# A change to a kernel

A Trainium2 kernel in raw Bass. Each change is traced through the code before it is run; then its result is given, and at the end why.

## The inputs

The reference program's inputs, by name, type and shape:

~~~text
L0_attn_x: float32 [16, 256, 128]
L0_attn_WQ_w: float32 [128, 128]
L0_attn_WQ_b: float32 [128]
L0_attn_WK_w: float32 [128, 128]
L0_attn_WK_b: float32 [128]
L0_attn_WV_w: float32 [128, 128]
L0_attn_WV_b: float32 [128]
L0_attn_Wo_w: float32 [128, 128]
L0_attn_Wo_b: float32 [128]
L0_ffn_router_w: float32 [8, 128]
L0_ffn_w_fc: float32 [8, 128, 512]
L0_ffn_b_fc: float32 [8, 512]
L0_ffn_w_proj: float32 [8, 512, 128]
L0_ffn_b_proj: float32 [8, 128]
L0_c: float32 [16, 128]
L0_wmod: float32 [128, 768]
~~~

## The kernel

This version passes the check below. Parts that the changes do not touch are left out, as marked.

~~~python
from contextlib import ExitStack
import numpy as np
import concourse.bass as bass
from concourse import mybir
F32 = mybir.dt.float32
F32R = mybir.dt.float32r
BF16 = mybir.dt.bfloat16
U32 = mybir.dt.uint32
I32 = mybir.dt.int32
ALU = mybir.AluOpType
ACT = mybir.ActivationFunctionType
AX = mybir.AxisListType.X
B, T, D = 16, 256, 128
HEADS, DK = 16, 8
P = 128
TILES = T // P
GROUPS = HEADS // 4
ROWS = 32
PARTS = 3 * DK
EXPERTS, HID = 8, 512
HC = HID // P
NTILES = B * TILES
EPS = 1e-5
SCALE = float(DK) ** -0.5
MASKED = -1.0e30
FIRST, LAST = 4, 12
assert (LAST - FIRST) % 2 == 0
GROUP_B = (LAST - 2, B - (LAST - 2))
GROUP_TILES = [n * TILES for n in GROUP_B]
GROUP_FROM = [0, GROUP_TILES[0]]
ROW_TILES = [2 * n + EXPERTS - 1 for n in GROUP_TILES]
ROW_FROM = [0, ROW_TILES[0]]
ALL_ROW_TILES = sum(ROW_TILES)
RING = 6
ROUNDS = ALL_ROW_TILES // RING
assert ALL_ROW_TILES % RING == 0
FIRST_ROUNDS = (ROW_TILES[0] - 1) // RING
PAIR = 2
assert GROUP_B[0] == PAIR * (ROUNDS - FIRST_ROUNDS - 1)
ROW = D + 2
SKIPPED = 1 << 20
ROUTE_LEN = EXPERTS + EXPERTS * EXPERTS + NTILES + ALL_ROW_TILES
RANKS_AT = 64
ROUTE_STEPS = 16
STAGE = HID + HC + D
class Step:
    def __init__(self, t, i=None, u=0):
        self.t, self.i, self.u = t, i, u
    def has(self, d):
        return 0 <= self.t + d < B
    def value(self, d, per, n):
        first = (self.t + d) * per + n
        if self.i is None:
            return first
        return self.i * (2 * per) + first
    def wait(self, eng, sem, d, per, n):
        if self.t + d >= 0:
            eng.wait_ge(sem, self.value(d, per, n))
    def slot_wait(self, eng, sems, d):
        b = self.t + d
        n = 16 * (b // 2 + 1)
        eng.wait_ge(sems[b % 2], n if self.i is None else self.i * 16 + n)
    def hold(self, eng, sem, d, per, n, passed):
        if self.t + d >= 0:
            eng.wait_ge(sem, self.value(d, per, n))
            if self.i is not None:
                eng.sem_inc(passed, 1)
# ... lines 68 to 84 left out
def steps(eng, emit):
    for t in range(-1, FIRST):
        emit(Step(t))
    with eng.Fori(0, (LAST - FIRST) // 2) as i:
        for u in range(2):
            emit(Step(FIRST + u, i, u))
    for t in range(LAST, B + 2):
        emit(Step(t))
USES = {
# ... lines 94 to 104 left out
MISC = [use for slot in sorted(USES) for use in USES[slot]]
RESIDUAL_AT, QKV_AT, NORMALISE_AT = 7, (7, 8), 10
TILES_AT = max(slot for slot in USES for name, _ in USES[slot] if name == "heads1") + 1
TILES_IN = HEADS - TILES_AT
LONE = 4
SEARCH, MARK, RANK, PLACE = (TILES_IN + n for n in range(4))
assert PLACE + 2 < LONE * RING
SORT_PARTS = (0, 4, 6, 12, 16, 18, 24, 28, 30, 36, 38, 40, 40, 40, 40, 40)
assert SORT_PARTS[-1] == 2 * GROUP_TILES[0]
MAX_AT = {5: (0, 1,), 6: (2, 3,), 7: (4, 5,), 8: (6, 7,), 9: (8, 9,), 10: (10, 11,), 11: (12, 13,), 12: (14, 15,)}
BANK = {name: n % 2 for n, (name, _) in enumerate(MISC)}
def before(name, s):
    at = [n for n, (x, _) in enumerate(MISC) if x == name][0]
    bank = at % 2
    for back in range(0, 3):
        for n in range(len(MISC) - 1, -1, -1):
            if n % 2 != bank or (back == 0 and n >= at):
                continue
            x, d = MISC[n]
            if 0 <= s.t - back + d < B:
                return x, d - back
    return None
def block_program(nc, x, c_t, wmod, wqkv, bqkv, wo, bo, router, w_fc, b_fc, w_proj, b_proj,
                  cos, sin, ident, causal, route, places, blank, out):
    with ExitStack() as ctx:
        def sb(name, shape, dt=F32):
            return ctx.enter_context(nc.sbuf_tensor(name, shape, dt))
        def psum(name):
            return ctx.enter_context(nc.psum_tensor(name, [P, 512], F32))
        def sem(name):
            return ctx.enter_context(nc.semaphore(name))
        def parted(name, shapes):
            sizes = [int(np.prod(shape)) for shape in shapes]
            whole = sb(name, [P, sum(sizes)])
            parts, at = [], 0
            for shape, size in zip(shapes, sizes):
                dims = [f"x{n}" for n in range(len(shape))]
                kw = {d: v for d, v in zip(dims[1:], shape[1:])}
                parts.append(whole[:, at:at + size].rearrange(f"p ({' '.join(dims)}) -> p {' '.join(dims)}", **kw))
                at += size
            return whole, parts
        early_a, (cos_s, rope_a, rope_b, roped) = parted("early_a", [(TILES, 256)] * 4)
        early_b, (sin_s, proj_b, proj_g, z, z2, x1_now, h2_now) = parted(
            "early_b", [(TILES, 256)] + [(TILES, D)] * 5 + [(T,)])
        ident_s = sb("ident_s", [P, P])
        ident_b = sb("ident_b", [P, P], BF16)
        causal_s = sb("causal_s", [P, 2, P])
        mask_q = sb("mask_q", [P, 2, P], BF16)
        wqkv_s = sb("wqkv_s", [P, 384])
        bqkv_s = sb("bqkv_s", [P, 384])
        wo_s = sb("wo_s", [P, P])
        bo_s = sb("bo_s", [P, P])
        router_s = sb("router_s", [P, EXPERTS])
        wfc_s = sb("wfc_s", [P, EXPERTS, STAGE])
        wproj_s = sb("wproj_s", [P, EXPERTS, HC, P])
        route_s = sb("route_s", [P, ROUTE_LEN])
        places_s = sb("places_s", [P, 2, NTILES], U32)
        blank_s = sb("blank_s", [P, ROW], U32)
        half_s = sb("half_s", [P, TILES])
        c_s = sb("c_s", [P, B])
        c_exp = sb("c_exp", [P, B])
        c_den = sb("c_den", [P, B])
        c_sig = sb("c_sig", [P, B])
        c_silu = sb("c_silu", [P, B])
        mod = sb("mod", [P, B, 4])
        gate_sign = sb("gate_sign", [B, 2 * D])
        gate_neg = sb("gate_neg", [B, 2 * D])
        gate_size = sb("gate_size", [B, 2 * D])
        gate_row = sb("gate_row", [B, 4 * D])
        gates = sb("gates", [P, B, 4 * D])
        x_in = [sb(f"x_in{n}", [P, TILES, D]) for n in range(2)]
        stats = sb("stats", [P, TILES, 6])
# ... lines 177 to 187 left out
        k_stack = [k_stacks[:, n] for n in range(2)]
        maxima = sb("maxima", [P, TILES, HEADS])
        qm_stack = sb("qm_stack", [P, GROUPS, T], F32R)
        probs = sb("probs", [P, 8, 384])
# ... lines 192 to 229 left out
        def over_of(t, size):
            flat = t[:].rearrange("p " + " ".join(f"x{n}" for n in range(len(t.shape) - 1)) + " -> p ("
                                  + " ".join(f"x{n}" for n in range(len(t.shape) - 1)) + ")")
            return flat[:, 0:size]
# ... lines 234 to 254 left out
        ps_max = [psum(f"ps_max{n}") for n in range(3)]
# ... lines 256 to 258 left out
        gate_dram = nc.dram_tensor("gate_rows", [B, 4 * D], F32).ap()
        sorted_dram = nc.dram_tensor("sorted_rows", [ALL_ROW_TILES * P, ROW], F32).ap()
        result_dram = nc.dram_tensor("results", [B * T * 2, D], F32).ap()
# ... lines 262 to 272 left out
        S = {n: sem(n) for n in names}
# ... lines 274 to 296 left out
        def expert_at(i, u):
            v = expert_of[:].rearrange("o (i u) -> o i u", u=RING)
            return v[:, bass.ds(i + u // RING, 1), u % RING]
        def halves(v, m):
            return v.rearrange("p a (g f i) -> p a g f i", f=2, i=4)[:, :, :, m, :]
        def round_of(n):
            return n // RING, n % RING
        @block.sync
        def _(sp):
            for dst, src in ((c_s[:], c_t), (wmod_s, wmod)):
                sp.dma_start(dst, src).then_inc(S["loaded_a"], 16)
            sp.dma_start(x_in[0][:], x_v[0]).then_inc(x_loaded[0], 16)
            sp.dma_start(ident_s[:], ident).then_inc(S["loaded_b"], 16)
            for dst, src in (
                (causal_s[:], causal), (wqkv_s[:], wqkv), (bqkv_s[:], bqkv.broadcast_to([P, 384])),
# ... lines 312 to 314 left out
            def emit(s):
                if s.has(2):
                    s.wait(sp, S["z_done"], 0, 2, 2)
                    sp.dma_start(x_in[s.t % 2][:], s.pick(x_v, 0, 2)).then_inc(x_loaded[s.t % 2], 16)
                if s.has(-1):
                    s.wait(sp, S["x1_done"], -3, 1, 1)
                    sp.dma_start(x_res[(s.t - 1) % 2][:], s.pick(x_v, 0, -1)).then_inc(xres_loaded[(s.t - 1) % 2], 16)
                if s.t == -1:
                    for dst, src in ((wo_s[:], wo), (bo_s[:], bo.broadcast_to([P, D])), (router_s[:], router)):
                        sp.dma_start(dst, src).then_inc(S["loaded_o"], 16)
                    sp.wait_ge(S["gate_done"], 3)
                    sp.dma_start(gate_dram, gate_row[:]).then_inc(S["gate_out"], 16)
                if s.t == 0:
                    sp.wait_ge(S["gate_out"], 16)
                    sp.dma_start(gates[:].rearrange("p b d -> p (b d)"),
                                 gate_dram.rearrange("(o b) d -> o (b d)", o=1).broadcast_to([P, B * 4 * D])
                                 ).then_inc(S["gate_in"], 16)
                if s.t == 1:
                    for dst, src in ((route_s[:], route.broadcast_to([P, ROUTE_LEN])), (places_s[:], places),
                                     (blank_s[:], blank.broadcast_to([P, ROW]))):
                        sp.dma_start(dst, src).then_inc(S["loaded_w"], 16)
                    for dst, src in ((wfc_s[:, :, 0:HID], w_fc), (wfc_s[:, :, HID:HID + HC], b_fc)):
                        sp.dma_start(dst, src).then_inc(S["loaded_c"], 16)
                if s.t == 2:
                    for dst, src in ((wproj_s[:], w_proj), (wfc_s[:, :, HID + HC:], b_proj.broadcast_to([P, EXPERTS, D]))):
                        sp.dma_start(dst, src).then_inc(S["loaded_c"], 16)
                if s.t == 3:
                    sp.wait_ge(S["loaded_w"], 48)
                    sp.dma_start(sorted_dram.rearrange("(p t) r -> p t r", p=P),
                                 blank_s[:].bitcast(F32).rearrange("p (o r) -> p o r", o=1).broadcast_to([P, ALL_ROW_TILES, ROW])
                                 ).then_inc(S["blank_out"], 16)
            steps(sp, emit)
            sorted_v = sorted_dram.rearrange("(i u p) r -> p i u r", u=RING, p=P)
            def load_row(i, u):
                if not isinstance(i, int):
                    sp.wait_ge(y_sent[u], i * 16)
                    sp.sem_inc(S["sp_passed"], 1)
                elif i > 0:
                    sp.wait_ge(y_sent[u], 16 * i)
                sp.dma_start(row_in[u], sorted_v[:, bass.ds(i, 1), u, :].rearrange("p i r -> p (i r)")
                             ).then_inc(row_loaded[u], 16)
            def load_pairs(n):
                if n >= 4:
                    sp.wait_ge(S["y_summed"], PAIR * (n - 3))
                for b in range(PAIR):
                    sp.dma_start(y_pair[n % 4][:, b].rearrange("p a k d -> p a (k d)"), pair_v[:, PAIR * n + b]
                                 ).then_inc(pairs_in[n], 16)
            def store(n):
                sp.wait_ge(S["final_done"], PAIR * (n + 1))
                sp.dma_start(out_v[:, PAIR * n:PAIR * (n + 1)].rearrange("p b a d -> p (b a) d"),
                             x1[:, PAIR * n:PAIR * (n + 1)].rearrange("p b a d -> p (b a) d")).then_inc(S["written"], 16)
# ... lines 366 to 395 left out
        def _(pool):
# ... lines 397 to 407 left out
            def tails(group, k):
                js = slice(GROUP_FROM[group], GROUP_FROM[group] + GROUP_TILES[group])
                nc.gpsimd.tensor_copy(rows[:, js, D:D + 1].rearrange("p n o -> p (n o)"), share[:, k, js]).then_inc(S["tails_done"], 1)
                nc.gpsimd.tensor_copy(rows[:, js, D + 1:D + 2].bitcast(U32).rearrange("p n o -> p (n o)"),
                                      places_s[:, k, js]).then_inc(S["tails_done"], 1)
                pool.wait_ge(S["tails_done"], 4 * group + 2 * k + 2)
            def sort_rows(group, k, tiles, signal):
                for n in tiles:
                    nc.gpsimd.indirect_dma_start(
                        sorted_dram, bass.IndirectOffsetOnAxis(ap=slots[:, k, n:n + 1], axis=0),
                        rows[:, n, :], None).then_inc(S[signal], 16)
            def send(i, u):
                pool.wait_ge(S["y_done"], i * RING + (u + 1))
                if not isinstance(i, int):
                    pool.sem_inc(S["pool_passed"], 1)
                nc.gpsimd.indirect_dma_start(
                    result_dram, bass.IndirectOffsetOnAxis(ap=row_in[u][:, D + 1:D + 2].bitcast(U32), axis=0),
                    y_out[u], None, bounds_check=B * T * 2 - 1, oob_is_err=False).then_inc(y_sent[u], 16)
            def emit(s):
                def sort_some(part):
# ... lines 428 to 442 left out
                def keep_causal(m):
                    if s.has(-1):
                        s.hold(pool, S["exp_done"], -1, 16, 2 * m + 2, S["pool_passed"])
                        two = probs[:, 2 * m % 8:2 * m % 8 + 2, 0:T]
                        nc.gpsimd.affine_select(two, two, [[0, 2], [0, 2], [1, P]], ALU.is_ge, 0.0, base=0,
                                                channel_multiplier=-1).then_inc(S["causal_done"], 1)
# ... lines 449 to 507 left out
                if s.has(-2):
# ... lines 509 to 511 left out
                    nc.gpsimd.tensor_tensor(s.pick(rows_v, 1, -2)[:, :, 0:D], row_scaled[:],
                                            m[:, 3 * D:4 * D].rearrange("p (o d) -> p o d", o=1).broadcast_to(wide),
                                            ALU.add).then_inc(S["rows_done"], 1)
                rope(2)
                sort_some(2)
# ... lines 517 to 537 left out
            def final(b):
                pool.wait_ge(S["y_gated"], b + 1)
                nc.gpsimd.tensor_tensor(x1[:, b], y_gated[b % 2], x1[:, b], ALU.add).then_inc(S["final_done"], 1)
            for i in range(FIRST_ROUNDS + 1, ROUNDS):
                for u in range(RING):
# ... lines 543 to 550 left out
        def _(act_e):
            act_e.wait_ge(S["loaded_a"], 32)
            nc.scalar.activation(c_exp[:], c_s[:], ACT.Exp, scale=-1.0).then_inc(S["c_exp_done"], 1)
            def gelu(i, u):
                act_e.wait_ge(S["up_mm"], i * RING + (u + 1))
                for hc in range(HC):
                    if hc == HC - 1:
                        nc.scalar.activation(y_bias[u % 3], staged[u % 3][:, HID + HC:], ACT.Copy, scale=row_in[u][:, D:D + 1])
                    nc.scalar.activation(act[u % 2][:, hc, :], ps_sc[u % 2][:, hc * P:(hc + 1) * P], ACT.Gelu_apprx_tanh,
                                         bias=staged[u % 3][:, HID + hc:HID + hc + 1]).then_inc(S["gelu_done"], 1)
            def turned_out(i, u):
                act_e.wait_ge(S["x_turned"], i * RING + (u + 1))
                nc.scalar.activation(row_t[u % 2], ps_max[2 * (u % 2)][:, 0:P], ACT.Copy).then_inc(S["row_t_done"], 1)
            def gelu_and_turned(i, u):
                gelu(i, u)
                if not (isinstance(i, int) and i * RING + u + 2 >= ALL_ROW_TILES):
                    turned_out(i, u + 2)
            def gap_exponential(group):
                js = slice(GROUP_FROM[group], GROUP_FROM[group] + GROUP_TILES[group])
                act_e.wait_ge(S["gap_done"], group + 1)
                nc.scalar.activation(gap_exp[:, js], gap[:, js], ACT.Exp).then_inc(S["gap_exp_done"], 1)
            def emit(s):
                def high_parts(n):
                    s.wait(act_e, S["roped_done"], 0, 1, 1)
                    if s.t == 0:
                        act_e.wait_ge(S["zeroed"], 8)
                    which, parts, slots, name, old = (
                        (1, k_parts, (0, 2), "k_high", "k_tr"), (0, q_parts, (0, 1), "q_high", "qm_tr"))[n]
                    s.wait(act_e, S[old], -1, 2, 2)
                    src = roped.rearrange("p a (w h d) -> p a w h d", w=2, h=HEADS)[:, :, which]
                    for slot in slots:
                        nc.scalar.activation(parts[:, :, :, slot * DK:(slot + 1) * DK], src,
                                             ACT.Copy).then_inc(S[name], 1)
                def exp(h):
                    s.wait(act_e, S["score_mm"], -1, 16, h + 1)
                    if h >= 8:
                        s.wait(act_e, S["pv_mm"], -1, 4, h // 4 - 1)
                    else:
                        s.wait(act_e, S["pv_mm"], -2, 4, h // 4 + 3)
                    nc.scalar.activation(probs[:, h % 8, :], ps_sc[h % 2][:, 0:384], ACT.Exp,
                                         scale=SCALE).then_inc(S["exp_done"], 1)
                def heads_out(g, d):
                    s.wait(act_e, S["pv_mm"], d, 4, g + 1)
                    s.wait(act_e, S["heads_tr"], d - 2, 2, 2)
                    nc.scalar.activation(heads_t[(s.t + d) % 2][:, g, :], ps_pv[:, 0:T],
                                         ACT.Copy).then_inc(S["heads_done"], 1)
                def take_out(name):
# ... lines 598 to 604 left out
                    elif name in ("k0", "k1", "q0", "q1"):
# ... lines 606 to 610 left out
                        else:
                            s.wait(act_e, S["max_mm"], -1, 16, 16)
                        nc.scalar.activation(dst[:, 2 * n:2 * n + 2, :].rearrange("p g t -> p (g t)"),
                                             bank[:], ACT.Copy).then_inc(S[f"{which}_stacked"], 1)
# ... lines 615 to 643 left out
                        if h % 4 == 3 and h > 4:
                            heads_out(h // 4 - 1, -1)
                    for name, d in USES.get(h, []):
                        if s.has(d):
                            take_out(name)
                        if name == "qm0" and s.has(-2):
                            heads_out(3, -2)
                    if h in (0, 1) and s.has(0):
                        high_parts(h)
                if s.t == LAST:
                    gap_exponential(0)
            steps(act_e, emit)
            for n in range(TILES_IN, LONE * RING):
                gelu_and_turned(*round_of(n))
                if n == RANK:
                    gap_exponential(1)
            with act_e.Fori(LONE, ROUNDS - 1) as i:
                for u in range(RING):
                    gelu_and_turned(i, u)
            for u in range(RING):
                gelu_and_turned(ROUNDS - 1, u)
        @block.vector
        def _(dve):
            dve.wait_ge(S["loaded_b"], 96)
            for n in range(2):
                nc.vector.tensor_copy(mask_q[:, n, :], causal_s[:, 0, :]).then_inc(S["masks_ready"], 1)
            nc.vector.tensor_copy(ident_b[:], ident_s[:]).then_inc(S["masks_ready"], 1)
            nc.vector.tensor_scalar(strict[:], causal_s[:, 0, :], 0.0, None, ALU.is_lt).then_inc(S["masks_ready"], 1)
            nc.vector.tensor_scalar(ones[:], causal_s[:, 0, :], 0.0, None, ALU.is_le).then_inc(S["masks_ready"], 1)
            dve.wait_ge(S["c_exp_done"], 1)
            nc.vector.tensor_scalar_add(c_den[:], c_exp[:], 1.0).then_inc(S["c_den_done"], 1)
            dve.wait_ge(S["c_den_done"], 1)
            nc.vector.reciprocal(c_sig[:], c_den[:]).then_inc(S["c_sig_done"], 1)
            dve.wait_ge(S["c_sig_done"], 1)
            nc.vector.tensor_tensor(c_silu[:], c_s[:], c_sig[:], ALU.mult).then_inc(S["silu_done"], 1)
            dve.wait_ge(S["mod_mm"], 1)
            for n in range(4):
                nc.vector.tensor_scalar_add(mod[:, :, n], ps_max[0][:, n * B:(n + 1) * B],
                                            float(n % 2)).then_inc(S["mod_done"], 1)
            dve.wait_ge(S["gate_mm"], 1)
            g = ps_max[1][0:B, 0:2 * D]
            nc.vector.tensor_scalar(gate_sign[:], g, 0.0, 2.0, ALU.is_ge, ALU.mult).then_inc(S["sign_done"], 1)
            nc.vector.tensor_scalar(gate_neg[:], g, -1.0, 0.25, ALU.mult, ALU.max).then_inc(S["neg_done"], 1)
            dve.wait_ge(S["neg_done"], 1)
            nc.vector.tensor_tensor(gate_size[:], g, gate_neg[:], ALU.max).then_inc(S["size_done"], 1)
            dve.wait_ge(S["sign_done"], 1)
            dve.wait_ge(S["size_done"], 1)
            nc.vector.tensor_scalar_add(gate_row[:, 2 * D:3 * D], ps_max[1][0:B, 2 * D:3 * D], 1.0).then_inc(S["gate_done"], 1)
            nc.vector.tensor_copy(gate_row[:, 3 * D:4 * D], ps_max[1][0:B, 3 * D:4 * D]).then_inc(S["gate_done"], 1)
            nc.vector.scalar_tensor_tensor(out=gate_row[:, 0:2 * D], in0=gate_sign[:], scalar=-1.0, in1=gate_size[:],
                                           op0=ALU.add, op1=ALU.mult).then_inc(S["gate_done"], 1)
            def statistics(s, d, src, st, mo, sd, md):
                for a in range(TILES):
                    nc.vector.bn_stats(st[:, a, :], src[:, a, :]).then_inc(S[sd], 1)
                s.hold(dve, S[sd], d, 2, 2, S["dve_passed"])
                for a in range(TILES):
                    nc.vector.bn_aggr(mo[:, a, :], st[:, a, :]).then_inc(S[md], 1)
            def normalise(s, d, src, mo, rs, zz, rd, zd, readers):
                s.wait(dve, S[rd], d, 1, 1)
                s.wait(dve, S[readers], d - 1, 1, 1)
                if readers == "z2_tr":
                    s.wait(dve, S["row_scaled"], d - 1, 1, 1)
                for a in range(TILES):
                    nc.vector.tensor_scalar(zz[:, a, :], src[:, a, :], mo[:, a, 0:1], rs[:, a:a + 1],
                                            ALU.subtract, ALU.mult).then_inc(S[zd], 1)
            def stage(i, u):
                e = dve.value_load(expert_at(i, u), min_val=0, max_val=EXPERTS - 1)
                nc.vector.tensor_copy(staged[u % 3], wfc_s[:, bass.ds(e, 1), :].rearrange("p o c -> p (o c)"))
                nc.vector.tensor_copy(staged_proj[u % 3].rearrange("p c d -> p (c d)"),
                                      wproj_s[:, bass.ds(e, 1)].rearrange("p o c d -> p (o c d)")
                                      ).then_inc(S["staged_done"], 1)
            def weighted(i, u):
                dve.wait_ge(S["down_mm"], i * RING + (u + 1))
                nc.vector.scalar_tensor_tensor(out=y_out[u], in0=ps_y[u % 2][:, 0:D], scalar=row_in[u][:, D:D + 1],
                                               in1=y_bias[u % 3], op0=ALU.mult, op1=ALU.add).then_inc(S["y_done"], 1)
            def final(b):
                n = b // PAIR
                if b % PAIR == 0:
                    dve.wait_ge(pairs_in[n], 16 * PAIR)
                yp = y_pair[n % 4][:, b % PAIR]
                nc.vector.tensor_tensor(y_sum[b % 2], yp[:, :, 0, :], yp[:, :, 1, :], ALU.add).then_inc(S["y_summed"], 1)
                dve.wait_ge(S["y_summed"], b + 1)
                gate = gates[:, b, D:2 * D].rearrange("p (o d) -> p o d", o=1).broadcast_to([P, TILES, D])
                if b >= 2:
                    dve.wait_ge(S["final_done"], b - 1)
                nc.vector.tensor_tensor(y_gated[b % 2], y_sum[b % 2], gate, ALU.mult).then_inc(S["y_gated"], 1)
                dve.wait_ge(S["y_gated"], b + 1)
            def tile(i, u):
                left = ALL_ROW_TILES - (i * RING + u) if isinstance(i, int) else ALL_ROW_TILES
                weighted(i, u)
                if left > 3:
                    stage(i, u + 3)
            def first_tile():
                dve.wait_ge(S["pv_mm"], 4 * B)
                dve.wait_ge(S["expert_done"], 1)
                dve.wait_ge(S["loaded_c"], 64)
                dve.wait_ge(S["v_done"], B)
                for u in range(3):
                    stage(0, u)
            def find_top(tiles):
                lg = logits[:].rearrange("p b (a e) -> p (b a) e", a=TILES)
                for n in tiles:
                    nc.vector.max(top[:, n, :], lg[:, n, :]).then_inc(S["top_done"], 1)
                dve.wait_ge(S["top_done"], tiles[-1] + 1)
                for n in tiles:
                    nc.vector.max_index(top_at[:, n, :], top[:, n, :], lg[:, n, :]).then_inc(S["at_done"], 1)
            def choose(group):
# ... lines 751 to 760 left out
                to = slice(js.start + group, js.stop + group)
                nc.vector.tensor_tensor(chosen[:, to], hot[:, 0, js], hot[:, 1, js], ALU.add).then_inc(S["chosen_done"], 1)
            def read_ranks(group, bank):
                dve.wait_ge(S["rank_mm"], group + 1)
                n = (GROUP_TILES[group] + 1) * EXPERTS
                to = slice(GROUP_FROM[group] + group, GROUP_FROM[group] + group + GROUP_TILES[group] + 1)
                nc.vector.tensor_copy(ranks[:, to].rearrange("p n e -> p (n e)"), bank[:, RANKS_AT:RANKS_AT + n]
                                      ).then_inc(S["ranks_read"], 1)
            def first_tiles(group):
# ... lines 770 to 782 left out
                nc.vector.reciprocal(first, gap_den[:, js]).then_inc(S["shared"], 1)
                nc.vector.tensor_reduce(tiles_of[:], over[:, :, 0:nt], AX, ALU.add).then_inc(S["route_step"], 1)
                dve.wait_ge(S["shared"], 2 * group + 1)
                nc.vector.tensor_tensor(share[:, 1, js], first, gap_exp[:, js],
# ... lines 787 to 792 left out
                dve.wait_ge(S["route_step"], done + 4)
                nc.vector.tensor_reduce(base_0[:], ahead[:], AX, ALU.add).then_inc(S["route_step"], 1)
                dve.wait_ge(S["route_step"], done + 5)
                nc.vector.tensor_scalar_add(base[:], base_0[:], float(ROW_FROM[group])).then_inc(S["route_step"], 1)
                dve.wait_ge(S["route_step"], done + 6)
            def place(group):
# ... lines 799 to 810 left out
                for k in range(2):
                    nc.vector.tensor_reduce(slot_f[:, k, js], slot_hot[:, k, js], AX, ALU.add).then_inc(S["route_step"], 1)
                dve.wait_ge(S["route_step"], done + 11)
                nc.vector.tensor_copy(slots[:, :, js], slot_f[:, :, js]).then_inc(S["slots_done"], 1)
            def experts_of_tiles(group):
                done = ROUTE_STEPS * group + 3
                ts = slice(ROW_FROM[group], ROW_FROM[group] + ROW_TILES[group])
                wide = [1, ROW_TILES[group], EXPERTS]
                nc.vector.tensor_tensor(reached[:, 0:ROW_TILES[group]], tile_r[:, ts].rearrange("p (n o) -> p n o", o=1).broadcast_to(wide),
                                        base[0:1].rearrange("p (o e) -> p o e", o=1).broadcast_to(wide),
                                        ALU.is_ge).then_inc(S["route_step"], 1)
                dve.wait_ge(S["route_step"], done + 12)
                nc.vector.tensor_reduce(reached_n[:, ts], reached[:, 0:ROW_TILES[group]], AX, ALU.add).then_inc(S["route_step"], 1)
                dve.wait_ge(S["route_step"], done + 13)
                nc.vector.tensor_scalar_add(expert_of[:, ts], reached_n[:, ts], -1.0).then_inc(S["expert_done"], 1)
            def emit(s):
                def rope_sum():
                    s.wait(dve, S["rope_done"], 0, 5, 5)
                    s.wait(dve, S["q_high"], -1, 2, 2)
                    nc.vector.tensor_tensor(roped, rope_a, rope_b, ALU.add).then_inc(S["roped_done"], 1)
                def low_parts(n):
                    which, parts, of, to, high, low = (
                        (1, k_parts, 0, 1, "k_high", "k_low"), (0, q_parts, 0, 2, "q_high", "q_low"))[n]
                    s.wait(dve, S[high], 0, 2, 2)
                    src = roped.rearrange("p a (w h d) -> p a w h d", w=2, h=HEADS)[:, :, which]
                    nc.vector.tensor_tensor(parts[:, :, :, to * DK:(to + 1) * DK], src,
                                            parts[:, :, :, of * DK:(of + 1) * DK].bitcast(F32),
                                            ALU.subtract).then_inc(S[low], 1)
                def divide(a):
                    s.wait(dve, S["heads_tr"], -2, 2, a + 1)
                    m = misc[BANK[f"heads{a}"]][:].rearrange("p (h r) -> p h r", h=HEADS)
                    nc.vector.reciprocal(rsum[:, a, :], m[:, :, DK]).then_inc(S["rsum_done"], 1)
                    s.wait(dve, S["rsum_done"], -2, 2, a + 1)
                    s.wait(dve, S["attn_tr"], -3, 1, 1)
                    nc.vector.tensor_tensor(attn[:, a], m[:, :, 0:DK],
                                            rsum[:, a, :].rearrange("p (h o) -> p h o", o=1).broadcast_to([P, HEADS, DK]),
                                            ALU.mult).then_inc(S["attn_done"], 1)
                def residual():
                    s.wait(dve, S["wo_mm"], -2, 1, 1)
                    if s.t == 2:
                        dve.wait_ge(S["loaded_o"], 48)
                        dve.wait_ge(S["gate_in"], 16)
                    bias = bo_s[:].rearrange("p (o d) -> p o d", o=1).broadcast_to([P, TILES, D])
                    gate = s.pick(gates[:], 1, -2)[:, 0:D].rearrange("p (o d) -> p o d", o=1).broadcast_to([P, TILES, D])
                    nc.vector.tensor_tensor(proj_b, misc[BANK["wo"]][:, 0:T].rearrange("p (a d) -> p a d", a=TILES),
                                            bias, ALU.add).then_inc(S["wo_bias"], 1)
                    s.wait(dve, S["wo_bias"], -2, 1, 1)
                    nc.vector.tensor_tensor(proj_g, proj_b, gate, ALU.mult).then_inc(S["wo_gated"], 1)
                    s.wait(dve, S["wo_gated"], -2, 1, 1)
                    s.slot_wait(dve, xres_loaded, -2)
                    s.wait(dve, S["x1_kept"], -3, 1, 1)
                    nc.vector.tensor_tensor(x1_now, proj_g, x_res[s.t % 2][:], ALU.add).then_inc(S["x1_done"], 1)
                    s.wait(dve, S["x1_done"], -2, 1, 1)
                def maxima_of(h):
                    s.wait(dve, S["max_mm"], 0, 16, h + 1)
                    nc.vector.tensor_reduce(maxima[:, 0, h:h + 1], ps_max[h % 3][:, 0:128], AX, ALU.max)
                    nc.vector.tensor_reduce(maxima[:, 1, h:h + 1], ps_max[h % 3][:, 128:384], AX,
                                            ALU.max).then_inc(S["max_done"], 1)
                if s.has(0):
                    rope_sum()
                if s.has(1):
                    s.slot_wait(dve, x_loaded, 1)
                    statistics(s, 1, x_in[(s.t + 1) % 2], stats, moments, "stats_done", "moments_done")
                if s.has(0):
                    low_parts(0)
                if s.has(-2):
                    divide(0)
                if s.has(0):
                    low_parts(1)
                if s.has(-2):
                    divide(1)
                if s.has(1):
                    normalise(s, 1, x_in[(s.t + 1) % 2], moments, rstd, z, "rstd_done", "z_done", "zt_done")
                for h in range(HEADS):
                    if s.t == B + 1 and h >= TILES_AT:
                        if h == TILES_AT:
                            first_tile()
                        tile(*round_of(h - TILES_AT))
                    if s.has(0):
                        for m in MAX_AT.get(h, ()):
                            maxima_of(m)
                    if h == RESIDUAL_AT and s.has(-2):
                        residual()
                        statistics(s, -2, x1_now, stats2, moments2, "stats2_done", "moments2_done")
                    if h in QKV_AT and s.has(1):
# ... lines 896 to 899 left out
                        nc.vector.tensor_tensor(qkv[:, a, :], misc[BANK[f"qkv{a}"]][:, 0:384], bqkv_s[:],
                                                ALU.add).then_inc(S["qkv_done"], 1)
                    if h == NORMALISE_AT and s.has(-2):
                        normalise(s, -2, x1_now, moments2, rstd2, z2, "rstd2_done", "z2_done", "z2_tr")
# ... lines 904 to 910 left out
                if s.has(0):
                    s.wait(dve, S["max_done"], 0, 16, 16)
                    m = maxima[:].rearrange("p a (h o) -> p (a h) o", o=1)
                    v = q_parts[:].rearrange("p a h r -> p (a h) r")
# ... lines 915 to 959 left out
        def _(pe):
            def take(name, s):
                prev = before(name, s)
                if prev:
                    who, d = prev
                    sem_name, per, k = freed[who]
                    s.wait(pe, S[sem_name], d, per, k)
                return misc[BANK[name]]
            def rank(group, bank):
# ... lines 969 to 974 left out
                for n in range(nt):
                    later = nt - n
                    last = nc.tensor.matmul(
                        bank[:, RANKS_AT + (n + 1) * EXPERTS:RANKS_AT + (nt + 1) * EXPERTS].rearrange("p (n e) -> p n e", e=EXPERTS),
                        ones[:], chosen[:, at + n:at + n + 1, :].broadcast_to([P, later, EXPERTS]),
                        start=False, stop=(n == nt - 1), skip_group_check=True)
                last.then_inc(S["rank_mm"], 1)
            def turn(i, u):
                n = u // RING + 1
                pe.wait_ge(row_loaded[u % RING], i * 16 + 16 * n)
                nc.tensor.transpose(ps_max[2 * (u % 2)][:, 0:P], row_in[u % RING][:, 0:D], ident_s[:]).then_inc(S["x_turned"], 1)
            def up(i, u):
                pe.wait_ge(S["row_t_done"], i * RING + (u + 1))
                pe.wait_ge(S["staged_done"], i * RING + (u + 1))
                for hc in range(HC):
                    last = nc.tensor.matmul(ps_sc[u % 2][:, hc * P:(hc + 1) * P], staged[u % 3][:, hc * P:(hc + 1) * P],
                                            row_t[u % 2], start=True, stop=True)
                last.then_inc(S["up_mm"], 1)
            def down(i, u):
                pe.wait_ge(S["gelu_done"], i * (RING * HC) + (u + 1) * HC)
                for hc in range(HC):
                    last = nc.tensor.matmul(ps_y[u % 2][:, 0:D], act[u % 2][:, hc, :],
                                            staged_proj[u % 3][:, hc, :],
                                            start=(hc == 0), stop=(hc == HC - 1))
                last.then_inc(S["down_mm"], 1)
            def tile(i, u):
                left = ALL_ROW_TILES - (i * RING + u) if isinstance(i, int) else ALL_ROW_TILES
                if left > 1:
                    up(i, u + 1)
                if left > 2:
                    turn(i, u + 2)
                if left == 1:
                    pe.wait_ge(S["y_done"], ALL_ROW_TILES - 2)
                down(i, u)
            def first_tile():
                pe.wait_ge(S["loaded_c"], 64)
                pe.wait_ge(S["max_done"], B * 16)
                pe.wait_ge(S["exp_done"], B * 16)
                pe.wait_ge(S["heads_done"], B * 4)
                turn(0, 0)
                turn(0, 1)
                up(0, 0)
            pe.wait_ge(S["silu_done"], 1)
            for n, j in enumerate((0, 1, 3, 4)):
                last = nc.tensor.matmul(ps_max[0][:, n * B:(n + 1) * B], wmod_s[:, j * D:(j + 1) * D], c_silu[:],
                                        start=True, stop=True)
            last.then_inc(S["mod_mm"], 1)
            for n, j in enumerate((2, 5, 4, 3)):
                last = nc.tensor.matmul(ps_max[1][0:B, n * D:(n + 1) * D], c_silu[:], wmod_s[:, j * D:(j + 1) * D],
                                        start=True, stop=True)
            last.then_inc(S["gate_mm"], 1)
            pe.wait_ge(S["masks_ready"], 5)
            pe.wait_ge(S["zeroed"], 8)
            def emit(s):
                def spread(which, n, parts, sem_name, d):
                    bank = take(f"{which}{n}", s)
                    for g in range(2):
                        for a in range(TILES):
                            src = parts[:, a, 4 * (2 * n + g):4 * (2 * n + g) + 4, :].rearrange("p h r -> p (h r)").bitcast(F32)
                            last = nc.tensor.transpose(bank[:, g * T + a * P:g * T + (a + 1) * P], src, ident_s[:])
                    last.then_inc(S[sem_name], 1)
                def scores_for_max(h):
                    if h >= 3:
                        s.wait(pe, S["max_done"], 0, 16, h - 2)
                    elif h == 0:
                        s.wait(pe, S["max_done"], -1, 16, 16)
                    if s.t == 0 and h == 0:
                        pe.wait_ge(S["mod_done"], 4)
                        pe.wait_ge(S["size_done"], 1)
                        pe.wait_ge(S["gate_done"], 3)
                    if h % 8 == 0:
                        s.wait(pe, S["k_stacked"], 0, 2, h // 8 + 1)
                        s.wait(pe, S["q_stacked"], 0, 2, h // 8 + 1)
                    g = h // 4
                    rows = slice(ROWS * (h % 4), ROWS * (h % 4) + PARTS)
                    ks = k_stack[s.t % 2][rows, g, :]
                    bank = ps_max[h % 3]
                    blocks = bank[:].rearrange("p (c k) -> p c k", k=P)
                    nc.tensor.matmul(blocks[:, 0:4:3, :], q_stack[rows, g, 0:P], ks.rearrange("p (c k) -> p c k", k=P),
                                     start=True, stop=False, skip_group_check=True)
                    nc.tensor.matmul(bank[:, P:3 * P], q_stack[rows, g, P:2 * P], ks,
                                     start=False, stop=False, skip_group_check=True)
                    nc.tensor.matmul(blocks[:, 0:4:2, :], ident_b[:], mask_q[:],
                                     start=False, stop=True, skip_group_check=True).then_inc(S["max_mm"], 1)
                def scores(h):
                    if h % 8 == 0:
                        s.wait(pe, S["qm_stacked"], -1, 2, h // 8 + 1)
                    if h >= 2:
                        s.wait(pe, S["exp_done"], -1, 16, h - 1)
                    else:
                        s.wait(pe, S["exp_done"], -2, 16, 15 + h)
                    g = h // 4
                    r = ROWS * (h % 4)
                    rows = slice(r, r + PARTS + 2)
                    ks = k_stack[(s.t - 1) % 2]
                    bank = ps_sc[h % 2]
                    blocks = bank[:].rearrange("p (c k) -> p c k", k=P)
                    nc.tensor.matmul(blocks[:, 0:4:2, :], ks[rows, g, 0:P], qm_stack[rows, g, :].rearrange("p (c q) -> p c q", q=P),
                                     start=True, stop=False, skip_group_check=True)
                    late = qm_stack[rows, g, P:2 * P].rearrange("p (o q) -> p o q", o=1).broadcast_to([PARTS + 2, 2, P])
                    nc.tensor.matmul(blocks[:, 1:4:2, :], ks[rows, g, P:2 * P], late,
                                     start=False, stop=True, skip_group_check=True).then_inc(S["score_mm"], 1)
                def weigh(g, d):
                    s.wait(pe, S["causal_done"], d, 8, 2 * g + 2)
                    if g == 0:
                        s.wait(pe, S["v_done"], d, 1, 1)
                    s.wait(pe, S["heads_done"], d, 4, g)
                    vw = v_wide[(s.t + d) % 2]
                    for a in range(TILES):
                        for w in range(4):
                            h = 4 * g + w
                            rows = slice(ROWS * w, ROWS * (w + 1))
                            last = nc.tensor.matmul(
                                ps_pv[rows, a * P:T], vw[:, a, h, :],
                                probs[:, h % 8, :].rearrange("p (c q) -> p c q", q=P)[:, a:3:2, :],
                                start=(a == 0), stop=(a == 1), skip_group_check=True)
                    last.then_inc(S["pv_mm"], 1)
                def fill(name):
                    if name[:2] == "qm":
# ... lines 1094 to 1101 left out
                    if name[:5] == "heads":
# ... lines 1103 to 1105 left out
                        for g in range(GROUPS):
                            last = nc.tensor.transpose(bank[:, g * P:(g + 1) * P],
                                                       heads_t[s.t % 2][:, g, a * P:(a + 1) * P], ident_s[:])
                        last.then_inc(S["heads_tr"], 1)
                    elif name == "attnT":
                        s.wait(pe, S["attn_done"], -2, 2, 2)
                        bank = take(name, s)
                        for a in range(TILES):
                            last = nc.tensor.transpose(bank[:, a * P:(a + 1) * P],
                                                       attn[:, a].rearrange("p h d -> p (h d)"), ident_s[:])
                        last.then_inc(S["attn_tr"], 1)
                    elif name == "zT":
                        s.wait(pe, S["z_done"], 1, 2, 2)
                        bank = take(name, s)
                        for a in range(TILES):
                            last = nc.tensor.transpose(bank[:, a * P:(a + 1) * P], z[:, a, :], ident_s[:])
                        last.then_inc(S["zt_done"], 1)
                    elif name == "wo":
                        s.wait(pe, S["attn_t_done"], -2, 1, 1)
# ... lines 1125 to 1127 left out
                        for a in range(TILES):
                            last = nc.tensor.matmul(bank[:, a * D:(a + 1) * D], attn_t[:, a * P:(a + 1) * P], wo_s[:],
                                                    start=True, stop=True)
                        last.then_inc(S["wo_mm"], 1)
                    elif name[:3] == "qkv":
                        a = int(name[3])
                        s.wait(pe, S["ht_done"], 1, 1, 1)
                        bank = take(name, s)
                        nc.tensor.matmul(bank[:, 0:384], h_t[:, a * P:(a + 1) * P], wqkv_s[:],
                                         start=True, stop=True).then_inc(S["qkv_mm"], 1)
                    elif name == "z2T":
                        s.wait(pe, S["z2_done"], -2, 2, 2)
                        bank = take(name, s)
                        for a in range(TILES):
                            last = nc.tensor.transpose(bank[:, a * P:(a + 1) * P], z2[:, a, :], ident_s[:])
                        last.then_inc(S["z2_tr"], 1)
                    elif name == "router":
                        s.wait(pe, S["h2_done"], -2, 1, 1)
                        bank = take(name, s)
                        for a in range(TILES):
                            last = nc.tensor.matmul(bank[:, a * EXPERTS:(a + 1) * EXPERTS], h2_now[:, a * P:(a + 1) * P],
                                                    router_s[:], start=True, stop=True)
                        last.then_inc(S["router_mm"], 1)
                        if s.t == LAST:
                            rank(0, bank)
# ... lines 1153 to 1179 left out
def kernel(**inputs):
# ... lines 1181 to 1188 left out
    def table(first, second):
        row = np.concatenate([first, second], 1)
        return np.tile(row, (1, 2 * HEADS)).reshape(TILES, P, 256).transpose(1, 0, 2)
    after = np.triu(np.full((P, P), MASKED, np.float32), 1)
# ... lines 1193 to 1217 left out
    for name, a in arrays.items():
        a = np.ascontiguousarray(a)
        feeds[f"in_{name}"] = a
        args.append(nc.dram_tensor(f"in_{name}", a.shape, mybir.dt.from_np(a.dtype), kind="ExternalInput").ap())
    args.append(nc.dram_tensor("out", (B, T, D), F32, kind="ExternalOutput").ap())
# ... lines 1223 to 1225 left out
~~~

## The check

Each version is built for the chip and then run in the instruction-level simulator with its race detector on. The run must end, and the outputs must be finite and agree with the reference within bounds. A version can fail by a data race, a semaphore race, a deadlock, NaN or inf, wrong values, a read of memory that it has not written, or a refusal by the build. The simulator fills memory that was never written with NaN and refuses most reads of bytes that still belong to an earlier tile. The race detector takes semaphore waits and drains, with what follows from them, as order. Queue order serves between TensorE's matmuls and transposes, except in the row-tile case below; on another engine it does not order a compute instruction's write after an earlier compute instruction's read, whatever the distance. It also counts as data races, when nothing orders them, two engines on one PSUM bank and 32-partition quadrant, reads included; two matmuls from different row tiles of one tiling mode into one bank and quadrant; and two Pool instructions in which different Q7 cores both read or both write the same 16 partitions, the cores being counted from each operand's start partition. A wait on an engine's compute instruction covers its earlier compute instructions. Most reads of SBUF or PSUM bytes last written under another tensor's name are refused, padding included.

## Change 1, to the kernel above

~~~diff
--- before.py
+++ after.py
@@ -147,9 +147,8 @@
         early_b, (sin_s, proj_b, proj_g, z, z2, x1_now, h2_now) = parted(
             "early_b", [(TILES, 256)] + [(TILES, D)] * 5 + [(T,)])
         ident_s = sb("ident_s", [P, P])
-        ident_b = sb("ident_b", [P, P], BF16)
         causal_s = sb("causal_s", [P, 2, P])
-        mask_q = sb("mask_q", [P, 2, P], BF16)
+        mask_q = sb("mask_q", [P, T])
         wqkv_s = sb("wqkv_s", [P, 384])
         bqkv_s = sb("bqkv_s", [P, 384])
         wo_s = sb("wo_s", [P, P])
@@ -665,9 +664,8 @@
         @block.vector
         def _(dve):
             dve.wait_ge(S["loaded_b"], 96)
-            for n in range(2):
-                nc.vector.tensor_copy(mask_q[:, n, :], causal_s[:, 0, :]).then_inc(S["masks_ready"], 1)
-            nc.vector.tensor_copy(ident_b[:], ident_s[:]).then_inc(S["masks_ready"], 1)
+            nc.vector.memset(mask_q[:, 0:P], 0.0).then_inc(S["masks_ready"], 1)
+            nc.vector.tensor_copy(mask_q[:, P:T], causal_s[:, 0, :]).then_inc(S["masks_ready"], 1)
             nc.vector.tensor_scalar(strict[:], causal_s[:, 0, :], 0.0, None, ALU.is_lt).then_inc(S["masks_ready"], 1)
             nc.vector.tensor_scalar(ones[:], causal_s[:, 0, :], 0.0, None, ALU.is_le).then_inc(S["masks_ready"], 1)
             dve.wait_ge(S["c_exp_done"], 1)
@@ -862,10 +860,13 @@
                     nc.vector.tensor_tensor(x1_now, proj_g, x_res[s.t % 2][:], ALU.add).then_inc(S["x1_done"], 1)
                     s.wait(dve, S["x1_done"], -2, 1, 1)
                 def maxima_of(h):
-                    s.wait(dve, S["max_mm"], 0, 16, h + 1)
-                    nc.vector.tensor_reduce(maxima[:, 0, h:h + 1], ps_max[h % 3][:, 0:128], AX, ALU.max)
-                    nc.vector.tensor_reduce(maxima[:, 1, h:h + 1], ps_max[h % 3][:, 128:384], AX,
-                                            ALU.max).then_inc(S["max_done"], 1)
+                    s.hold(dve, S["max_mm"], 0, 16, h + 1, S["dve_passed"])
+                    for a in range(TILES):
+                        n = (a + 1) * P
+                        last = nc.vector.tensor_tensor_reduce(
+                            ps_max[h % 3][:, a * P:a * P + n], ps_max[h % 3][:, a * P:a * P + n], mask_q[:, T - n:T], 1.0, MASKED,
+                            ALU.add, ALU.max, maxima[:, a, h:h + 1])
+                    last.then_inc(S["max_done"], 1)
                 if s.has(0):
                     rope_sum()
                 if s.has(1):
@@ -1023,7 +1024,7 @@
                 last = nc.tensor.matmul(ps_max[1][0:B, n * D:(n + 1) * D], c_silu[:], wmod_s[:, j * D:(j + 1) * D],
                                         start=True, stop=True)
             last.then_inc(S["gate_mm"], 1)
-            pe.wait_ge(S["masks_ready"], 5)
+            pe.wait_ge(S["masks_ready"], 4)
             pe.wait_ge(S["zeroed"], 8)
             def emit(s):
                 def spread(which, n, parts, sem_name, d):
@@ -1053,8 +1054,6 @@
                     nc.tensor.matmul(blocks[:, 0:4:3, :], q_stack[rows, g, 0:P], ks.rearrange("p (c k) -> p c k", k=P),
                                      start=True, stop=False, skip_group_check=True)
                     nc.tensor.matmul(bank[:, P:3 * P], q_stack[rows, g, P:2 * P], ks,
-                                     start=False, stop=False, skip_group_check=True)
-                    nc.tensor.matmul(blocks[:, 0:4:2, :], ident_b[:], mask_q[:],
                                      start=False, stop=True, skip_group_check=True).then_inc(S["max_mm"], 1)
                 def scores(h):
                     if h % 8 == 0:
~~~

### Trace

1. The hunks, in order:
   - SBUF: `ident_b` goes. `mask_q` becomes `[P, T]` fp32 in place of `[P, 2, P]` bf16.
   - Vector prologue: three `masks_ready` increments become two, from a memset of columns 0:128 and a copy of `causal_s[:, 0, :]` into 128:256.
   - `maxima_of`: `wait` becomes `hold` with `dve_passed`. Two `tensor_reduce` become two `tensor_tensor_reduce`, which write back into `ps_max[h % 3]` and give `maxima[:, a, h:h+1]`.
   - TensorE: the `masks_ready` threshold goes from 5 to 4.
   - `scores_for_max`: the identity matmul is removed, and the second matmul carries `stop=True` and the `max_mm` increment.

2. Space and names. The old bytes per partition are 256 for `ident_b` and 512 for `mask_q`, 768 together. The new `mask_q` takes 1024, a growth of 256 bytes. No printed line still names `ident_b`, and the only printed readers of `mask_q` are the new reductions.

3. Does the semaphore count match? Vector increments `masks_ready` at the memset, the copy, `strict` and `ones`: 1+1+1+1 = 4. Before, it was 2+1+2 = 5. TensorE waits for 4, so it passes only after all four finish. The printed code has no other waiter. TensorE also takes `ident_s` through this wait. The memset is still issued after `dve.wait_ge(S["loaded_b"], 96)`, so the loads of `ident_s` and `causal_s` stay ordered before every transpose.

4. Does Vector read its own `mask_q` without an order? The Trainium skill's VectorE page says the DRAIN does not make a same-engine read after a write safe, so a semaphore is needed. Vector never waits on `masks_ready` in printed lines. The first reduction waits for `max_mm` at value 1. That increment comes from a TensorE matmul issued after `pe.wait_ge(S["masks_ready"], 4)`. The chain is memset and copy, `masks_ready`, TensorE, `max_mm`, Vector, and it closes the question for both halves of the mask.

5. Mask geometry. For a = 0, n = 128: PSUM columns 0:128, mask columns 256-128 = 128 up to 256, the causal half. For a = 1, n = 256: PSUM columns 128:384, mask columns 0:256, zeros and then causal. The removed matmul wrote `blocks[:, 0:4:2, :]`, blocks 0 and 2, that is columns 0:128 and 256:384. Block 1 stayed unmasked. Column 256:384 meets mask columns 128:256 in the new form, so the sums agree. The operand lengths are equal, 128 with 128 and 256 with 256.

6. Arithmetic. The reduction adds, scales by 1.0 and takes a maximum seeded with `MASKED`, -1e30. Every row has at least its diagonal key unmasked, so a real score wins over the seed. Score plus -1e30 is finite in fp32. The mask is now fp32 rather than bf16, which does not alter any unmasked value.

7. Accumulation bits. The first matmul has `start=True` and writes blocks 0 and 3 on all 128 partitions. It clears the bits of the whole bank in all four quadrants. The second has `start=False` and writes 128:384, where bits are clear, so it overwrites. The skill's PSUM page says VectorE writes neither set nor clear the bits. The in-place sums left in a bank are therefore harmless: the next user of the bank begins with `start=True` and overwrites block 0, then 128:384 are overwritten with clear bits. Could block 0 count as an unfinished group, since its matmul has `stop=False`? That flag has no observable effect on hardware, and `scores` reads its blocks 0 and 2 in the same state under `skip_group_check=True`.

8. Operand legality. `in0` is PSUM, `in1` is SBUF, so only one tensor input is from PSUM. The output is fp32 in PSUM, a 4-byte write. The accumulator lands in SBUF as `[P, 1]`. Reading and writing share exactly one access pattern, and a PSUM operand excludes the 2-port modes that would disturb overlap. One SBUF tensor input means no cross-quadrant pair.

9. Order between TensorE and the new PSUM writes. Trip h = 0: the second matmul raises `max_mm` to 1, Vector reduces `ps_max[0]`, and `max_done` becomes 1. Trip h = 3: TensorE waits `max_done` for h-2 = 1 before writing `ps_max[0]`. Trip h = 15: it waits 13, and h = 12 used bank 0. Next step, h = 0 waits for all 16 of the earlier step, covering banks 0, 1 and 2. The increment sits on the a = 1 instruction, and a wait on it covers a = 0. At the tail, `first_tile` waits `B * 16` before `turn` touches `ps_max[0]` and `ps_max[2]`.

10. Row tiles. Heads h and h+3 use different 32-row strips and one bank. The full-array identity matmul between them is gone. Does anything still order them? h+3 waits for `max_done`, which follows `max_mm` on the last matmul of h. Both matmuls of one head share a strip, so queue order serves inside a head. Other users of the strips go to `ps_sc`, another bank.

11. Vector against Vector. The a = 0 and a = 1 writes are disjoint columns, and their accumulators are disjoint columns of `maxima`. A later write of the same bank passes through TensorE by step 9. The prologue reads of `ps_max[0]` and `ps_max[1]` are covered by the `mod_done`, `size_done` and `gate_done` waits at t = 0, h = 0. The write of `maxima` after the previous step's read sits behind the same `max_mm` value as before; the lines that consume `maxima` are partly left out.

12. `hold`. In the loop, t = 4 and 5 with the register term `i * 32`, it waits the same value as `wait` and then increments `dve_passed` 16 times a step. `statistics` already increments it. No printed line waits on `dve_passed`, so no count can be upset by the shown lines. The wait for `max_mm` reaches 16 per step, and TensorE still gives exactly one increment per head, so nothing blocks.

13. Readers of the stacks. ScalarE waits for `max_mm` 16 before overwriting `q_stack`. That increment now sits on the last reader, and covers the first matmul.

14. Weighing. No fault was found on a printed line. The riskiest new access is Vector's read of `mask_q`, its own earlier write; it is closed by `pe.wait_ge(S["masks_ready"], 4)` followed by the `max_mm` wait. Next is the in-place PSUM write, closed by the `max_done` waits. The remaining doubt lies in the builder's treatment of `tensor_tensor_reduce` with its positional arguments and in unseen waiters. The forecast is a pass.

Verdict before the run: it passes the check (chance of passing: 84 in 100).

### Result

The version passed the check. It also gave the right result on a Trainium2 chip.

## Why change 1 passed

A near version failed with a data race:

~~~text
RaceCondition: Single-core race (core 0)
WRITE(masked) without proper synchronization with prior op WRITE(masked) which is DVE instruction #35, but this WRITE is only synchronized with DVE instructions through #32.
Prior Instruction I-2979 : DVE TENSOR_TENSOR_REDUCE_ADD_MAX wait:S[max_mm]>=1 out=[dt.bfloat16@masked_set:[[384, 128], [1, 128]], dt.float32@maxima_set:[[32, 128], [1, 1]]] in=[dt.float32@ps_max0_set:[[512, 128], [1, 128]], dt.float32@mask_q_set+128:[[256, 128], [1, 128]], -1000000000000000000000000000000, 1] isa_opcode=174 verify=True op_name=TENSOR_TENSOR_REDUCE_ADD_MAX rd1_en=True subdim=0 shape=CustomDveShape.TTSS imm2=0.0 row=1 perf_max=0 stateful=False 
[cut]
~~~

From that version to this one:

~~~diff
--- before.py
+++ after.py
@@ -150,5 +150,4 @@
         causal_s = sb("causal_s", [P, 2, P])
         mask_q = sb("mask_q", [P, T])
-        masked = sb("masked", [P, 3 * P], BF16)
         wqkv_s = sb("wqkv_s", [P, 384])
         bqkv_s = sb("bqkv_s", [P, 384])
@@ -866,5 +865,5 @@
                         n = (a + 1) * P
                         last = nc.vector.tensor_tensor_reduce(
-                            masked[:, a * P:a * P + n], ps_max[h % 3][:, a * P:a * P + n], mask_q[:, T - n:T], 1.0, MASKED,
+                            ps_max[h % 3][:, a * P:a * P + n], ps_max[h % 3][:, a * P:a * P + n], mask_q[:, T - n:T], 1.0, MASKED,
                             ALU.add, ALU.max, maxima[:, a, h:h + 1])
                     last.then_inc(S["max_done"], 1)
~~~

The place where this could most easily have broken is the full-width output that each `tensor_tensor_reduce` must write beside its maximum. Here it goes back into `ps_max[h % 3]`, the bank it was read from. Successive heads of a step use different banks, and the two instructions of one head write disjoint columns, 0:128 and 128:384. The same bank returns at h + 3. Before Vector writes it again, TensorE has waited for `max_done` to count head h (the printed threshold `h - 2`, where `h` is the later head's own number), written new scores and raised `max_mm`, and the later head's `s.hold(dve, S["max_mm"], 0, 16, h + 1, ...)` waits for that. Across steps, head 0 waits for all 16 of the step before. So every repeated Vector write is ordered through TensorE.

The near version sent the output to a single SBUF tile, `masked`, used by all heads. Its message names WRITE against WRITE on `masked`, both on DVE: the prior one is the a = 0 reduction of head 0 (`wait:S[max_mm]>=1`, instruction #35), and the later write is synchronized only through #32. Vector does not wait on its own reduction between heads (its printed wait on `max_done`, for 16, comes after the last head of a step), and the `max_mm` wait of the next head does not follow from it, since within a step TensorE waits for `max_done` only from h = 3. The deciding rule, that queue order does not order two writes on Vector, comes from the message.

The trace in hindsight. Step 9 decided it, with step 11: "A later write of the same bank passes through TensorE by step 9" is the exact order that the near version lacked. Step 4 rightly closed the read of `mask_q`. Step 7 is false where it says `scores` "reads its blocks 0 and 2 in the same state"; `scores` writes blocks 0 and 2 of `ps_sc` by a matmul with `stop=False` and reads no PSUM. The point it supported stands, for the hardware, on the skill's word that the flag has no observable effect there. Steps 11 and 12 leaned on left-out lines for the consumers of `maxima` and other waiters. The result settles the doubt over the positional arguments and the builder.

To carry over. When a Vector reduction gains a full-width output, check what orders each later write of that output's bytes: an in-place PSUM bank may be covered by the producer's handshake, while one shared scratch tile has nothing between consecutive Vector writes.
